# A change to a kernel

A Trainium2 kernel in raw Bass. Each change is traced through the code before it is run; then its result is given, and at the end why.

## The inputs

From the reference program:

~~~python
kernel_name = 'mk_pixart_resid_d1_seqx_r8_8ba66b'
~~~

The reference program's inputs, by name, type and shape:

~~~text
x: float32 [128, 64, 128]
cond_1024: float32 [128, 128]
ctx_1024: float32 [128, 64, 128]
L0_xcond_attn1_wq: float32 [128, 1024]
L0_xcond_attn1_wk: float32 [128, 1024]
L0_xcond_attn1_wv: float32 [128, 1024]
L0_xcond_attn1_wo: float32 [1024, 128]
L0_xcond_attn1_bo: float32 [128]
L0_xcond_attn2_wq: float32 [128, 1024]
L0_xcond_attn2_wk: float32 [128, 1024]
L0_xcond_attn2_wv: float32 [128, 1024]
L0_xcond_attn2_wo: float32 [1024, 128]
L0_xcond_attn2_bo: float32 [128]
L0_xcond_ff_w1: float32 [128, 1024]
L0_xcond_ff_b1: float32 [1024]
L0_xcond_ff_w2: float32 [512, 128]
L0_xcond_ff_b2: float32 [128]
L0_xcond_norm1_w: float32 [128, 256]
L0_xcond_norm1_b: float32 [256]
L0_xcond_norm2_w: float32 [128, 256]
L0_xcond_norm2_b: float32 [256]
L0_xcond_norm3_w: float32 [128, 256]
L0_xcond_norm3_b: float32 [256]
L0_ffn_wqkv: float32 [24, 128]
L0_ffn_w1: float32 [8, 704, 128]
L0_ffn_w2: float32 [8, 128, 352]
~~~

## The kernel

This version passes the check below. Parts that the changes do not touch are left out, as marked.

~~~python
from contextlib import ExitStack
from itertools import count
import concourse.bass as bass
from concourse import mybir
F32 = mybir.dt.float32
F32R = mybir.dt.float32r
U32 = mybir.dt.uint32
ALU = mybir.AluOpType
ACT = mybir.ActivationFunctionType
AX_X = mybir.AxisListType.X
P = 128
EPS = 1e-5
def pixart_block_moe(nc, t_in, out):
    x_d, cond_d, ctx_d = t_in["x"], t_in["cond_1024"], t_in["ctx_1024"]
    B, S, D = x_d.shape
    assert D == P and ctx_d.shape[1] == S == 64
    INNER = t_in["L0_xcond_attn1_wq"].shape[1]
    DH = 64
    H = INNER // DH
    HG = 8
    HH = HG // 2
    DFF = t_in["L0_xcond_ff_w2"].shape[0]
    FT = DFF // P
    E, F2, _ = t_in["L0_ffn_w1"].shape
    F = F2 // 2
    CT = 512
    NT = CT // P
    NC = B * S // CT
# ... lines 29 to 49 left out
    WS = 2 * F + 3 * P
# ... lines 51 to 54 left out
    with ctx:
        def sem(name):
            return ctx.enter_context(nc.semaphore(name))
        def sb(name, shape, dt=F32, where=ctx):
            return where.enter_context(nc.sbuf_tensor(name, shape, dt))
        ident = sb("ident", [P, P])
# ... lines 61 to 99 left out
        hr = tb_hr[:, 0:CT]
        tb3 = sb("tb3", [1, 4, TMX])
        n1 = CT * (GROUPS[0][1] - GROUPS[0][0]) // P
        tb1 = tb_hr[0:1, 0:E * n1].rearrange("p (e n) -> p e n", e=E)
# ... lines 104 to 116 stand in the diff
            b_o = sa("b_o", [P, 2, D])
            b_1 = sa("b_1", [P, 2 * FT])
            b_2 = sa("b_2", [P, 1])
            with ExitStack() as working:
# ... lines 121 to 138 stand in the diff
                st = sw("st", [P, NT, 6])
                lv = [sw(f"lv{k}", [P, 8 if k else 12, NT]) for k in range(4)]
                rt_o = sw("rt_o", [P, NT, E])
                mx = sw("mx", [P, 2, HG])
                sm = sw("sm", [P, NT, HG])
# ... lines 144 to 157 stand in the diff
                condT = sg("condT", [P, B])
                emb = sg("emb", [B, 3, 2 * D])
                ones = sg("ones", [1, P])
        with ExitStack() as phase_b:
# ... lines 162 to 168 stand in the diff
            wt = sbb("wt", [P, 2, 2 * F])
            wd = sbb("wd", [P, 2, 3 * P])
            ux = sbb("ux", [P, 2, 3 * P])
            yo = sbb("yo", [P, TB, D])
            tg = sbb("tg", [P, TB], U32)
# ... lines 174 to 180 stand in the diff
        ld_m, ld_n = sem("ld_m"), sem("ld_n")
        ld_b = sem("ld_b")
        su_pe, su_act, su_dve = sem("su_pe"), sem("su_act"), sem("su_dve")
        emb_w = sem("emb_w")
        ld_x, ld_c, ld_xa, ld_xn, ld_y1 = sem("ld_x"), sem("ld_c"), sem("ld_xa"), sem("ld_xn"), sem("ld_y1")
# ... lines 186 to 193 stand in the diff
        backf = sem("backf")
        y1_done, y2_done, u_done, x1_done = sem("y1_done"), sem("y2_done"), sem("u_done"), sem("x1_done")
# ... lines 196 to 203 left out
        ff_done, gel, glu, glu_hi, glu_lo = sem("ff_done"), sem("gel"), sem("glu"), sem("glu_hi"), sem("glu_lo")
# ... lines 205 to 228 left out
        def mm3(ps, w, m, first=True, last=True, add=False):
            for n, (i, j) in enumerate([(1, 0), (0, 1), (0, 0)]):
                mm = nc.tensor.matmul(ps, w(i), m(j), start=(first and n == 0), stop=(last and n == 2))
            return mm
        def f32(ap):
            return ap.bitcast(F32)
        FK = [(k, min(P, F - k * P)) for k in range(3)]
        assert sum(w for k, w in FK) == F
        WEf = WE[:].rearrange("p e f -> p (e f)")
        SR = [psum[i] for i in range(4)]
# ... lines 239 to 249 stand in the diff
            return SR[n % 4] if n < N1 else [psum[i] for i in (0, 1, 2, 4)][(n - N1) % 4]
        t_of = {t: n for n, t in enumerate(tiles)}
# ... lines 252 to 254 left out
        places = [(NC + 1, 0, HG)] * 2 + [(i, u, h) for i in (NC + 1, NC + 2) for u in range(4) for h in range(HG + 1) if (i, u) != (NC + 1, 0)]
# ... lines 256 to 276 left out
        def ok(c):
            return not isinstance(c, int) or 0 <= c < NC
        def first(c):
            return isinstance(c, int) and c == 0
        def c_last(c):
            return isinstance(c, int) and c == NC - 1
        def live(i, u):
            return ok(i) if u < 2 else ok(i - 1)
        def before(i, u):
            return (i, u - 1) if u else (i - 1, 3)
        def after(i, u):
            return (i, u + 1) if u < 3 else (i + 1, 0)
        def seq(i, u):
            if first(i):
                return u
            if isinstance(i, int) and i == NC:
                return 4 * NC - 4 + u
            return 4 * i - 2 + u
# ... lines 295 to 299 left out
            for i in range(NC - 1, NC + 3):
                body(i)
# ... lines 302 to 321 stand in the diff
                  ((None, 3, "place", pl_out),))
        def place_at(c):
            return (1, 2) if isinstance(c, int) and c > NC - 3 else (4, 5)
        def misc_free(i, u):
            return [(done, i - lag + 1) for _, lag, _, done in STAGES[u] if ok(i - lag)]
# ... lines 327 to 338 left out
        def _(sp):
            sp.dma_start(rawc[:], cond_d).then_inc(ld_n, 16)
            def load_norm(n, done):
                sp.dma_start(rawn[:, n, :], t_in[f"L0_xcond_norm{n + 1}_w"]).then_inc(done, 16)
                sp.dma_start(brow[:, n, :], t_in[f"L0_xcond_norm{n + 1}_b"].unsqueeze(0)).then_inc(done, 16)
            def store_emb(lo, hi):
                last = t_of[("E", hi - 1)]
                sp.wait_ge(su_act, last + 1)
                sp.wait_ge(su_dve, last + 1)
                sp.dma_start(emb_s[:, lo * 2 * D:hi * 2 * D], emb[:, lo:hi, :].rearrange("p n k -> p (n k)")).then_inc(emb_w, 16)
            load_norm(0, ld_n)
            sp.dma_start(x_in[:], x_v[0]).then_inc(ld_x, 16)
# ... lines 351 to 357 stand in the diff
            load_attention(0)
            for n in (1, 2):
# ... lines 360 to 364 left out
            sp.dma_start(raw1[:], t_in["L0_xcond_ff_w1"]).then_inc(ld_m, 16)
            sp.dma_start(raw2[:], t_in["L0_xcond_ff_w2"].rearrange("(t p) n -> p t n", p=P)).then_inc(ld_m, 16)
            sp.dma_start(rawr[:], t_in["L0_ffn_wqkv"]).then_inc(ld_m, 16)
            for a in range(2):
                sp.dma_start(b_o[:, a, :], t_in[f"L0_xcond_attn{a + 1}_bo"].partition_broadcast(P)).then_inc(ld_b, 16)
            sp.dma_start(b_1[:], t_in["L0_xcond_ff_b1"].rearrange("(t p) -> p t", p=P), allow_slow_non_contiguous=True).then_inc(ld_b, 16)
            sp.dma_start(b_2[:], t_in["L0_xcond_ff_b2"].unsqueeze(1)).then_inc(ld_b, 16)
# ... lines 372 to 381 left out
            def load_experts(lo, hi):
                for e in range(lo, hi):
# ... lines 384 to 386 left out
                    sp.dma_start(raw_1[:, r, 0:5, :], t_in["L0_ffn_w1"][e, 0:5 * P, :].rearrange("(j p) n -> p j n", p=P)).then_inc(ld_e[r], 16)
                    sp.dma_start(raw_1[0:2 * F - 5 * P, r, 5, :], t_in["L0_ffn_w1"][e, 5 * P:2 * F, :]).then_inc(ld_e[r], 16)
                    sp.dma_start(raw_2[:, r, :], t_in["L0_ffn_w2"][e]).then_inc(ld_e[r], 16)
# ... lines 390 to 544 left out
        def _(pe):
            pe.wait_ge(consts, 3)
            pe.wait_ge(identity, 2)
            def setup(lo, hi):
                for n, tile in enumerate(tiles):
                    if lo <= n < hi:
                        setup_tile(n, tile)
            def setup_tile(n, tile):
                ps = setup_bank(n)
                if n >= 4:
                    pe.wait_ge(su_dve, n - 3)
                if tile[0] == "T":
                    _, a, k, g = tile
# ... lines 558 to 572 stand in the diff
                elif tile[0] == "C":
                    pe.wait_ge(ld_n, 48)
                    mm = nc.tensor.transpose(ps[:, 0:B], rawc[:], ident[:])
                else:
                    pe.wait_ge(su_dve, t_of[("C",)] + 1)
# ... lines 578 to 580 left out
                    mm = nc.tensor.matmul(ps[:, 0:2 * D], ones[:], brow[:, tile[1], :], start=False, stop=True)
                mm.then_inc(su_pe, 1)
            def wait(w):
                pe.wait_ge(*w)
            def keys(i, u, h, bank):
                a, g = divmod(u, 2)
                if a == 0:
                    pe.wait_ge(hx_lo[0], i + 1)
                else:
# ... lines 590 to 638 stand in the diff
                    mm = nc.tensor.transpose(bank[:, k * P:(k + 1) * P], src(k), ident[:])
                mm.then_inc(done, 1)
# ... lines 641 to 646 left out
            def glu_up(c, f):
# ... lines 648 to 651 left out
                elif c_last(c):
                    pe.wait_ge(glu, n - 1)
                elif not (isinstance(n, int) and n < 1):
                    pe.wait_ge(glu, n)
                for bank, col in zip(glu_banks(c, f), (f * P, DFF + f * P)):
                    mm = mm3(bank[:], lambda k: W1[:, k, col:col + P], lambda k: h3[:, k, :])
                mm.then_inc(ff_done, 1)
            def glu_down(c, f):
                pe.wait_ge(glu_lo, FT * c + f + 1)
                mm3(psF[:], lambda k: W2[:, k, f, :], lambda k: glu_buffers(c, f)[1][:, k, :], first=f == 0, last=f == FT - 1).then_inc(f2_done, 1)
            def router(c):
                for t in range(NT):
                    mm = nc.tensor.matmul(psM[:, t * 3 * E:(t + 1) * 3 * E], hr[:, t * P:(t + 1) * P], WR[:], start=True, stop=True)
                mm.then_inc(rm_done, 1)
            def place(c):
                bank = psM
# ... lines 668 to 675 left out
                nc.tensor.matmul(bank[:, 0:NT * E], allone[:], mc[:].rearrange("p t e -> p (t e)"), start=False, stop=True).then_inc(pl_done, 1)
# ... lines 677 to 681 left out
            def expert_turn(e):
                r = e % RAWS
                if e == 0:
                    pe.wait_ge(sub_done, 4 * seq(NC - 1, 3) + 4)
                    pe.wait_ge(glu, FT * (NC - 2))
                pe.wait_ge(ld_e[r], 48 * (e // RAWS + 1))
                bank = expert_bank(e, 0)
                for j in range(4):
                    mm = nc.tensor.transpose(bank[:, j * P:(j + 1) * P], raw_1[:, r, j, :], ident[:])
                mm.then_inc(eu_pe, 1)
                bank = expert_bank(e, 1)
                nc.tensor.transpose(bank[:, 0:P], raw_1[:, r, 4, :], ident[:])
                nc.tensor.transpose(bank[:, P:P + 64], raw_1[0:64, r, 5, :], ident[0:64, 0:64])
                mm = nc.tensor.transpose(bank[:, P + 64:2 * P + 64], raw_2[:, r, 0:P], ident[:])
                mm.then_inc(eu_pe, 1)
                bank = expert_bank(e, 2)
                nc.tensor.transpose(bank[:, 0:P], raw_2[:, r, P:2 * P], ident[:])
                mm = nc.tensor.transpose(bank[0:F - 2 * P, P:2 * P], raw_2[:, r, 2 * P:F], ident[:])
                mm.then_inc(eu_pe, 1)
            bA, bG, bX, bY = (psum[3], psum[0]), (psum[4], psum[1]), psum[5], psum[7]
            def turn_x(n, r, nth):
# ... lines 703 to 705 left out
                nc.tensor.transpose(bX[:, 0:P], xr[:, r, 0:D], ident[:]).then_inc(xt_pe, 1)
            def up(n, r):
                b = r % 2
                used = None if isinstance(n, int) and n < 2 else n - 2
                if isinstance(n, int) and n - GLU_TILE in (0, 1):
                    pe.wait_ge(glu, FT * NC - 1 + n - GLU_TILE)
# ... lines 712 to 720 left out
            def half_up(bank, r, at):
                for k, w in FK:
                    mm = nc.tensor.matmul(bank[0:w, k * P:(k + 1) * P], wt[:, r % 2, at + k * P:at + k * P + w], xT[:, r % 2, :], start=True, stop=True)
                mm.then_inc(up_pe, 1)
            def down(n, r):
# ... lines 726 to 729 left out
                for k, w in FK:
                    mm = nc.tensor.matmul(bY[:, 0:D], ux[0:w, r % 2, k * P:(k + 1) * P], wd[0:w, r % 2, k * P:(k + 1) * P],
                                          start=k == 0, stop=k == 2)
                mm.then_inc(y_pe, 1)
# ... lines 734 to 750 left out
            def slot(i, u):
                here, last, then = live(i, u), live(*before(i, u)), live(*after(i, u))
# ... lines 753 to 772 stand in the diff
                    bank = banks[j % len(banks)]
# ... lines 774 to 783 stand in the diff
                        pe.wait_ge(f2_out, i - 2)
                    if kind == "v":
                        values(i, u, x, bank)
# ... lines 787 to 794 stand in the diff
                            wait(w)
                        stage(i - lag)
# ... lines 797 to 806 left out
                for h in range(HG):
# ... lines 808 to 822 left out
                    if u == 2 and h == 3 and ok(i - 2) and not c_last(i - 2):
                        if here:
                            pe.wait_ge(sub_done, 4 * seq(i, u) + 4)
# ... lines 826 to 834 left out
                    if glu_here and h in (1, 3, 5):
                        if here and h == 1:
                            pe.wait_ge(sub_done, 4 * seq(i, u) + 4)
# ... lines 838 to 840 left out
                    if u == 3 and ok(i - 3) and h == place_at(i - 3)[0]:
                        for w in misc_free(li, lu):
                            wait(w)
                        place(i - 3)
                    fill(i, u, h)
                    if at_glu(i, u, h):
# ... lines 847 to 865 stand in the diff
            tiles_pe(START[2] - 1, last=True)
        @block.scalar
        def _(act):
            def copy(o, i):
                return nc.scalar.activation(o, i, ACT.Copy)
            def setup(lo, hi):
                for n, tile in enumerate(tiles):
                    if lo <= n < hi:
                        setup_copy(n, tile)
            def setup_copy(n, tile):
                ps = setup_bank(n)
                act.wait_ge(su_pe, n + 1)
                if tile[0] == "T":
                    _, a, k, g = tile
                    op = copy(wT[a][k][:, 4 * g:4 * g + 2, :].rearrange("p a b -> p (a b)"), ps[:, 0:2 * P])
# ... lines 881 to 889 stand in the diff
                    op = copy(condT[:, 0:B // 2], ps[:, 0:B // 2])
                else:
                    op = copy(emb[:, tile[1], D:2 * D], ps[:, D:2 * D])
                op.then_inc(su_act, 1)
# ... lines 894 to 906 stand in the diff
            def ln_hi(c, k):
                act.wait_ge(hx[k], c + 1)
                if k != 2:
                    copy(hr if k == 3 else hf[k][:], ln_bank(c, k)[:]).then_inc(hx_hi[k], 1)
                if k in (0, 2):
                    copy((hk if k == 0 else h3)[:, 0, :], ln_bank(c, k)[:]).then_inc(hx_hi[k], 1)
            def glu_act(c, f):
# ... lines 914 to 922 left out
                nc.scalar.activation(glu_buffers(c, f)[0], glu_banks(c, f)[1][:], ACT.Gelu, bias=b_1[:, FT + f:FT + f + 1]).then_inc(gel, 1)
            def glu_split(c, f):
                n = FT * c + f
                act.wait_ge(glu, n + 1)
                if not (isinstance(n, int) and n < 1):
                    act.wait_ge(f2_done, n - 1 if c_last(c) and f else n)
                gate, halves = glu_buffers(c, f)
                copy(halves[:, 0, :], gate).then_inc(glu_hi, 1)
# ... lines 931 to 936 left out
            def out_glu(c):
                act.wait_ge(f2_done, FT * c + FT)
                if not first(c):
                    act.wait_ge(rt_done, c)
                nc.scalar.activation(oT[:], psF[:], ACT.Identity, bias=b_2[:, 0:1]).then_inc(f2_out, 1)
            def mix_out(c):
                act.wait_ge(rm_done, c + 1)
                copy(oT[:, 0:NT * 3 * E], psM[:, 0:NT * 3 * E]).then_inc(mix_cp, 1)
# ... lines 945 to 947 left out
            def rows_copy(c):
                act.wait_ge(nrm[3], c + 1)
                copy(rows[:, 1, :, 0:D], rows[:, 0, :, 0:D]).then_inc(rw_cp, 1)
# ... lines 951 to 953 left out
            def expert_copy(e):
                if e == 0:
                    act.wait_ge(st_xn, 16 * NC)
                for k, (lo, hi) in enumerate(((0, 4 * P), (4 * P, 2 * F + P), (2 * F + P, WS))):
                    act.wait_ge(eu_pe, 3 * e + k + 1)
                    copy(WE[:, e, lo:hi], psS[(3 * e + k) % 2][:, 0:hi - lo]).then_inc(eu_act, 1)
            def context(c):
                act.wait_ge(cx, c + 1)
                copy(cT[:, 0, :], psM[:]).then_inc(cx_hi, 1)
            bA, bX, bY = (psum[3], psum[0]), psum[5], psum[7]
            def copy_x(n, r):
# ... lines 965 to 967 left out
                copy(xT[:, r % 2, :], bX[:, 0:P]).then_inc(xt_cp, 1)
# ... lines 969 to 973 left out
            def copy_a(n, r):
                if not (isinstance(n, int) and n < 2):
                    act.wait_ge(up_pe, 2 * n - 3)
                copy(wt[:, r % 2, 0:F], WEf[:, bass.ds(place_of(r), F)]).then_inc(wa_cp, 1)
# ... lines 978 to 996 left out
            def fill(i, u, h):
                for n in tiles_at(i, u, h):
                    if n == 0:
                        act.wait_ge(tb_done, 1)
                        act.wait_ge(eu_act, 3 * E)
                        act.wait_ge(o_done[1], NC)
# ... lines 1003 to 1006 left out
            def tiles_act(d, last=False):
                for r in range(TB):
                    step_act(TB * d + r, r, d if r >= 1 else d - 1, last and r == TB - 1)
            def slot(i, u):
# ... lines 1011 to 1025 stand in the diff
                             (0, 3, router_exp), (8, -1, lambda c: ln_hi(c, 0))),
                         3: ((3, 3, gate_exp),)}[u]
                for h in range(HG + 1):
# ... lines 1029 to 1038 left out
                    if h < HG and then:
                        keys_hi(*after(i, u), h, bank_of(i, u, "k", h))
# ... lines 1041 to 1052 stand in the diff
            act.wait_ge(ld_b, 64)
            rounds(act, lambda i: [slot(i, u) for u in range(4)])
# ... lines 1055 to 1062 left out
        def _(dve):
# ... lines 1064 to 1067 left out
            def setup(lo, hi):
                for n, tile in enumerate(tiles):
                    if lo <= n < hi:
                        setup_rest(n, tile)
            def setup_rest(n, tile):
                ps = setup_bank(n)
                dve.wait_ge(su_act, n + 1)
# ... lines 1075 to 1084 stand in the diff
                    op = tensor(lo, ps[:].rearrange("p (a b) -> p a b", a=4), f32(hi), ALU.subtract)
                elif tile[0] == "R":
                    op = nc.vector.tensor_copy(WR[:, 2 * E:], ps[:, 2 * E:3 * E])
                elif tile[0] == "C":
                    op = nc.vector.tensor_copy(condT[:, B // 2:], ps[:, B // 2:B])
                else:
                    op = nc.vector.tensor_scalar(emb[:, tile[1], 0:D], ps[:, 0:D], 1.0, None, ALU.add)
                op.then_inc(su_dve, 1)
            def heads(ap):
                return ap.rearrange("p (h k) -> p h k", h=HG)
# ... lines 1095 to 1113 stand in the diff
                    nc.vector.bn_stats(s[:, t, :], src[:, t, :]).then_inc(stat[k], 1)
                dve.wait_ge(stat[k], z + 4)
                me, M2e, mo, M2o = s[:, :, 1], s[:, :, 2], s[:, :, 4], s[:, :, 5]
                tensor(v[:, 0, :], me, mo, ALU.add).then_inc(stat[k], 1)
                tensor(v[:, 1, :], me, mo, ALU.subtract).then_inc(stat[k], 1)
# ... lines 1119 to 1141 left out
            def ln1_mod(c):
# ... lines 1143 to 1150 left out
                tensor(h1[:], h1[:], mod[:, :, D:2 * D], ALU.add).then_inc(mods[0], 1)
            def ln_lo(c, k):
                dve.wait_ge(hx_hi[k], 2 * c + 2 if k == 0 else c + 1)
                dst = hk if k == 0 else h3
                tensor(dst[:, 1, :], ln_bank(c, k)[:], f32(dst[:, 0, :]), ALU.subtract).then_inc(hx_lo[k], 1)
            tiles3 = lambda ap: ap.rearrange("p (t d) -> p t d", t=NT)
            def after_attn1(c):
                dve.wait_ge(o_done[0], c + 1)
                dve.wait_ge(bias_done[0], c + 1)
                tensor(y1r[:], tiles3(psO[:]), y1r[:], ALU.add).then_inc(y1_done, 1)
# ... lines 1161 to 1167 left out
            def after_attn2(c):
                dve.wait_ge(o_done[1], c + 1)
                dve.wait_ge(bias_done[1], c + 1)
                tensor(y2r[:], tiles3(psO[:]), y2r[:], ALU.add).then_inc(y2_done, 1)
# ... lines 1172 to 1248 left out
            def place_out(c):
                bank = psM
# ... lines 1251 to 1353 left out
            def fill(i, u, h):
                for n in tiles_at(i, u, h):
                    if n == 0:
                        dve.wait_ge(tb_done, 1)
                        dve.wait_ge(eu_act, 3 * E)
                        dve.wait_ge(o_done[1], NC)
# ... lines 1360 to 1363 left out
            def no_pause():
                pass
# ... lines 1366 to 1371 stand in the diff
                    if here:
                        peak(i, u, p)
                    if u == 1 and p == 0 and ok(i - 3):
                        norm4(i - 3)
                    if p >= 4 - EARLY and here:
# ... lines 1377 to 1383 left out
                hooks = {0: ((1, 2, after_attn2), (5, 1, context), (7, 3, after_glu)),
                         1: ((4, 2, stats3), (6, 2, norm3), (8, -1, ln1_stats)),
                         2: ((1, 0, after_attn1), (2, 3, router_sum), (4, 3, router_dot), (3, 2, lambda c: ln_lo(c, 2)), (4, -1, ln1), (6, 2, lambda c: c_last(c) or glu_mul(c, 0)), (7, 2, lambda c: c_last(c) or glu_split_lo(c, 0)), (8, -1, lambda c: ln_lo(c, 0)), (8, 3, top_first)),
                         3: ((0, 3, top_second), (1, 3, counts), (4, 0, stats2), (place_at(i - 3)[1], 3, place_out), (6, 3, gates), (7, 0, norm2))}[u]
                if isinstance(i, int) and (i, u) == (NC, 0):
                    table_a(0, no_pause)
                    table_b(0, no_pause)
                    table_c(0, no_pause)
# ... lines 1392 to 1401 stand in the diff
                    if u == 3 and ok(i - 2) and not c_last(i - 2) and h in (3, 5, 7):
                        glu_mul(i - 2, h // 2)
                    if u == 3 and ok(i - 2) and not c_last(i - 2) and h in (4, 6, 8):
# ... lines 1405 to 1407 left out
                            stage(i - lag)
                    fill(i, u, h)
# ... lines 1410 to 1421 stand in the diff
            tensor(W2[:, 1], raw2[:], f32(W2[:, 0]), ALU.subtract).then_inc(su_dve, 1)
            rounds(dve, lambda i: [slot(i, u) for u in range(4)])
# ... lines 1424 to 1455 left out
        def _(pool):
            nc.gpsimd.memset(ident[:], 0.0).then_inc(identity, 1)
            pool.wait_ge(identity, 1)
            nc.gpsimd.affine_select(out=ident[:], in_=ident[:], compare_op=ALU.not_equal, fill=1.0, base=0,
                                    pattern=[[-1, P]], channel_multiplier=1).then_inc(identity, 1)
# ... lines 1461 to 1465 left out
            nc.gpsimd.memset(chunk_ids[:], CT).then_inc(made, 1)
# ... lines 1467 to 1471 left out
            def number(dst, pattern, start, by):
                n = [count for _, count in pattern]
                size = int(n[0] * (n[1] if len(n) > 1 else 1))
                src = iot[:, 0:size] if len(n) == 1 else iot[:, 0:size].rearrange("p (a b) -> p a b", a=n[0])
                nc.gpsimd.iota(src, pattern=pattern, base=start, channel_multiplier=by).then_inc(made, 1)
                made_n[0] += 1
                pool.wait_ge(made, made_n[0])
                nc.gpsimd.tensor_copy(dst, src).then_inc(made, 1)
# ... lines 1480 to 1492 left out
            def prob(i, u, p):
                pool.wait_ge(rec_done, 4 * seq(i, u) + p + 1)
                v = pr[:, p, :].rearrange("p (h k) -> p h k", h=HG)
                tensor(v, v, sm[:, p, :].unsqueeze(2).broadcast_to([P, HG, 64]), ALU.mult).then_inc(prob_done, 1)
# ... lines 1497 to 1521 left out
            def add_bias(c, a):
# ... lines 1523 to 1526 left out
                tensor(row[:], row[:], b_o[:, a, :].unsqueeze(1).broadcast_to([P, NT, D]), ALU.add).then_inc(bias_done[a], 1)
# ... lines 1528 to 1532 left out
            def router_sub(c):
                pool.wait_ge(rt_peak, c + 1)
                tensor(qk4, qk4, pairs(rt_max, 3), ALU.subtract).then_inc(rt_sub, 1)
# ... lines 1536 to 1589 left out
            def slot(i, u):
                here = live(i, u)
# ... lines 1592 to 1597 left out
                for h in range(HG + 1):
                    if h < NT and here:
                        prob(i, u, h)
                    for at, lag, stage in hooks:
                        if at == h and ok(i - lag):
# ... lines 1603 to 1608 stand in the diff
            ln1_rstd(0)
            rounds(pool, lambda i: [slot(i, u) for u in range(4)])
# ... lines 1611 to 1629 left out
def kernel(**inputs):
# ... lines 1631 to 1635 left out
    arrays, t_in = {}, {}
    for name in _INS:
        a = _np.ascontiguousarray(inputs[name])
        arrays[f"in_{name}_dram"] = a
        t_in[name] = nc.dram_tensor(f"in_{name}_dram", a.shape, _mybir.dt.from_np(a.dtype), kind="ExternalInput").ap()
# ... lines 1641 to 1644 left out
~~~

## The check

Each version is built for the chip and then run in the instruction-level simulator with its race detector on. The run must end, and the outputs must be finite and agree with the reference within bounds. A version can fail by a data race, a semaphore race, a deadlock, NaN or inf, wrong values, a read of memory that it has not written, or a refusal by the build. The simulator fills memory that was never written with NaN and refuses most reads of bytes that still belong to an earlier tile. The race detector takes semaphore waits and drains, with what follows from them, as order. Queue order serves between TensorE's matmuls and transposes, except in the row-tile case below; on another engine it does not order a compute instruction's write after an earlier compute instruction's read, whatever the distance. It also counts as data races, when nothing orders them, two engines on one PSUM bank and 32-partition quadrant, reads included; two matmuls from different row tiles of one tiling mode into one bank and quadrant; and two Pool instructions in which different Q7 cores both read or both write the same 16 partitions, the cores being counted from each operand's start partition. A wait on an engine's compute instruction covers its earlier compute instructions. Most reads of SBUF or PSUM bytes last written under another tensor's name are refused, padding included.

## Change 1, to the kernel above

~~~diff
--- before.py
+++ after.py
@@ -104,13 +104,13 @@
         with ExitStack() as phase_a:
             def sa(name, shape, dt=F32):
                 return sb(name, shape, dt, phase_a)
-            M0, V0 = sa("M0", [P, 2, H, D], F32R), sa("V0", [P, 2, H, D], F32R)
+            M0, WV0, WO0 = sa("M0", [P, 2, H, D], F32R), sa("WV0", [P, 2, INNER], F32R), sa("WO0", [P, H // 2, D])
             hk = sa("hk", [P, 2, CT], F32R)
             hf0 = sa("hf0", [P, CT])
             x_in = sa("x_in", [P, NT, D])
             h1 = sa("h1", [P, NT, D])
-            M1, V1 = sa("M1", [P, 2, H, D], F32R), sa("V1", [P, 2, H, D], F32R)
-            Mw, Vw = [M0, M1], [V0, V1]
+            M1, WV1, WO1 = sa("M1", [P, 2, H, D], F32R), sa("WV1", [P, 2, INNER], F32R), sa("WO1", [P, H // 2, D])
+            Mw, WV, WO = [M0, M1], [WV0, WV1], [WO0, WO1]
             W1 = sa("W1", [P, 2, 2 * DFF], F32R)
             W2 = sa("W2", [P, 2, FT, D], F32R)
             WR = sa("WR", [P, 3 * E])
@@ -121,18 +121,19 @@
                 def sw(name, shape, dt=F32):
                     return sb(name, shape, dt, working)
                 kp = sw("kp", [P, HG, CT])
-                vp = sw("vp", [P, 2 * NT, CT])
+                vp = sw("vp", [P, NT, CT])
+                os = sw("os", [P, HH, CT])
                 pr = sw("pr", [P, NT, CT])
                 pt = sw("pt", [P, NT, CT])
                 hf = [hf0, sw("hf1", [P, CT])]
                 cT = sw("cT", [P, 2, CT], F32R)
                 c_in = sw("c_in", [P, NT, D])
-                mod = sw("mod", [P, NT, 2 * D])
                 h3 = sw("h3", [P, 2, CT], F32R)
                 tmp = sw("tmp", [P, NT, D])
                 res = sw("res", [P, NT, D])
                 y1r = sw("y1r", [P, NT, D])
                 y2r = sw("y2r", [P, NT, D])
+                mod = sw("mod", [P, NT, 2 * D])
                 gl = sw("gl", [P, 2, CT], F32R)
                 oT = sw("oT", [P, CT])
                 htm = sw("htm", [P, NT, D])
@@ -144,14 +145,15 @@
             with ExitStack() as staging:
                 def sg(name, shape, dt=F32):
                     return sb(name, shape, dt, staging)
-                raw, rawo = [], []
-                for a in range(2):
-                    raw.append([sg(f"raw{a}{k}", [P, INNER]) for k in range(3)])
-                    rawo.append(sg(f"rawo{a}", [P, H // 2, D]))
+                raw, wT = [[], []], [[], []]
+                raw[0] += [sg("raw00", [P, INNER]), sg("raw01", [P, INNER])]
+                wT[0] += [sg("wT00", [P, H // 2, P]), sg("wT01", [P, H // 2, P])]
+                raw[0].append(sg("raw02", [P, INNER]))
+                raw[1] += [sg(f"raw1{k}", [P, INNER]) for k in range(3)]
+                wT[1] += [sg(f"wT1{k}", [P, H // 2, P]) for k in range(2)]
                 raw1 = sg("raw1", [P, 2 * DFF])
                 raw2 = sg("raw2", [P, FT, D])
                 rawr = sg("rawr", [3 * E, D])
-                wT = [[sg(f"wT{a}{k}", [P, H // 2, P]) for k in range(3)] for a in range(2)]
                 rawn = sg("rawn", [P, 3, 2 * D])
                 brow = sg("brow", [1, 3, 2 * D])
                 rawc = sg("rawc", [B, D])
@@ -162,7 +164,7 @@
             def sbb(name, shape, dt=F32):
                 return sb(name, shape, dt, phase_b)
             WE = sbb("WE", [P, E, WS])
-            skip = sbb("skip", [P, 8 * H * D + 3 * CT + 2 * NT * D - E * WS + 4 * DFF + 2 * FT * D + 2 * D + 64 + 32])
+            skip = sbb("skip", [P, 5 * H * D + 4 * INNER + 3 * CT + 2 * NT * D - E * WS + 4 * DFF + 2 * FT * D + 2 * D + 64 + 32])
             xr = sbb("xr", [P, TB, RW])
             xT = sbb("xT", [P, 2, P])
             sl = sbb("sl", [P, 2, 3 * P])
@@ -174,7 +176,8 @@
             cb = [[sbb(f"cb{q}{k}", [P, NT * D]) for k in range(3)] for q in range(4)]
         psum = [ctx.enter_context(nc.psum_tensor(f"ps{i}", [P, CT], F32)) for i in range(8)]
         psS, psM, psT, psF, psO = psum[0:2], psum[2], psum[3:6], psum[6], psum[7]
-        RINGS = ([psS[0], *psT, psF, psS[1]], [psS[0], *psT, psF, psS[1]], [psF, *psT], [psT[2], psT[0], psT[1]])
+        TURNED, WEIGHED, SCORED = [*psT, psS[0]], [*psT, psS[1]], [psS[0], *psT]
+        RINGS = ([*psT, *psS, psF], [*psT, *psS, psF], [*psT, psF], [*psT])
         FIRST_KEYS = [psum[5], psum[6], psum[3]]
         consts, identity = sem("consts"), sem("identity")
         ld_w = [sem(f"ld_w{a}") for a in range(2)]
@@ -186,8 +189,11 @@
         ld_mod = [sem(f"ld_mod{n}") for n in range(3)]
         s_done, max_done, sub_done, exp_done = sem("s_done"), sem("max_done"), sem("sub_done"), sem("exp_done")
         sum_done, rec_done, prob_done = sem("sum_done"), sem("rec_done"), sem("prob_done")
-        T_done, pt_done = sem("T_done"), sem("pt_done")
-        v_done, vp_even, vp_odd = sem("v_done"), sem("vp_even"), sem("vp_odd")
+        T_done, pt_act, pt_dve = sem("T_done"), sem("pt_act"), sem("pt_dve")
+        wv_hi, wv_lo = sem("wv_hi"), sem("wv_lo")
+        v_done, vp_done = sem("v_done"), sem("vp_done")
+        w_done, os_done = sem("w_done"), sem("os_done")
+        seen = sem("seen")
         k_done, kp_done = sem("k_done"), sem("kp_done")
         o_done = [sem(f"o_done{a}") for a in range(2)]
         bias_done = [sem(f"bias_done{a}") for a in range(2)]
@@ -239,11 +245,10 @@
         tiles = [("C",), ("E", 0)]
         NE = len(tiles)
         def attention_tiles(a):
-            return ([("T", a, k, g) for k in range(3) for g in range(H // 8)]
-                    + [("M", a, g) for g in range(H // 4)] + [("V", a, g) for g in range(H // 4)])
+            return ([("T", a, k, g) for k in range(2) for g in range(H // 8)]
+                    + [("M", a, g) for g in range(H // 4)])
         tiles += attention_tiles(0)
         N1 = len(tiles)
-        NV = N1 - H // 4
         tiles += attention_tiles(1) + [("E", 1), ("E", 2), ("R",)]
         NSU = len(tiles)
         def setup_bank(n):
@@ -302,20 +307,21 @@
         def k_count(i, u, h):
             return HG * seq(i, u) + h + 1
         EARLY = 2
-        def v_count(i, u, s):
-            return 2 * NT * seq(i, u) + s + 1
+        def v_count(i, u, t):
+            return NT * seq(i, u) + t + 1
         def products(i, u):
-            return ([("v", s) for s in range(2 * NT)] if live(i, u) else []) + ([("k", h) for h in range(HG)] if live(*after(i, u)) else [])
+            return ([("v", t) for t in range(NT)] if live(i, u) else []) + ([("k", h) for h in range(HG)] if live(*after(i, u)) else [])
         def bank_of(i, u, kind, x):
             return RINGS[u][products(i, u).index((kind, x)) % len(RINGS[u])]
         def emptied(i, u, kind, x):
-            return [(vp_even, v_count(i, u, x)), (vp_odd, v_count(i, u, x))] if kind == "v" else [(kp_done, k_count(*after(i, u), x))]
+            return [(vp_done, v_count(i, u, x))] if kind == "v" else [(kp_done, k_count(*after(i, u), x))]
         def left_in(i, u, bank):
             made = [at for at in products(i, u) if bank_of(i, u, *at) is bank]
             return emptied(i, u, *made[-1]) if made else []
-        def half_of(s):
-            t, e = divmod(s, 2)
-            return t, slice(64 * e, 64 * e + 64)
+        def turned(i, u, p):
+            return (pt_dve if p % 2 else pt_act), 2 * seq(i, u) + p // 2 + 1
+        def weighed(i, u, b):
+            return os_done, 4 * seq(i, u) + b + 1
         STAGES = (((2, 1, "ln2", hx_hi[1]), (4, 1, "context", cx_lo), (6, 3, "backf", x1_done)),
                   ((4, 3, "ln4", hx_hi[3]), (7, 3, "router", mix_cp)),
                   ((2, 2, "ln3", hx_lo[2]), (6, -1, "ln1", hx_lo[0])),
@@ -351,7 +357,7 @@
             def load_attention(a):
                 for k, n in enumerate(("wq", "wk", "wv")):
                     sp.dma_start(raw[a][k][:], t_in[f"L0_xcond_attn{a + 1}_{n}"]).then_inc(ld_w[a], 16)
-                sp.dma_start(rawo[a][:], t_in[f"L0_xcond_attn{a + 1}_wo"].rearrange("(t p) n -> p t n", p=P)).then_inc(ld_w[a], 16)
+                sp.dma_start(WO[a][:], t_in[f"L0_xcond_attn{a + 1}_wo"].rearrange("(t p) n -> p t n", p=P)).then_inc(ld_w[a], 16)
             def load_mod(c, n):
                 for s in range(2):
                     sp.dma_start(mod[64 * s:64 * s + 64], emb_v[c, n, s].partition_broadcast(64)).then_inc(ld_mod[n], 16)
@@ -558,15 +564,13 @@
                     pe.wait_ge(ld_w[a], 64)
                     for i in range(4):
                         mm = nc.tensor.transpose(ps[:, i * P:(i + 1) * P], raw[a][k][:, (4 * g + i) * P:(4 * g + i + 1) * P], ident[:])
-                elif tile[0] in "MV":
-                    kind, a, g = tile
-                    pe.wait_ge(su_dve, t_of[("T", a, 2, 1)] + 1)
+                elif tile[0] == "M":
+                    _, a, g = tile
+                    pe.wait_ge(su_dve, t_of[("T", a, 1, 1)] + 1)
                     for i in range(4):
                         h = 8 * (g // 2) + 2 * i + g % 2
                         lo = 64 * (h % 2)
-                        w = wT[a][1 if kind == "M" else 2][lo:lo + 64, h // 2, :]
-                        m = wT[a][0][lo:lo + 64, h // 2, :] if kind == "M" else rawo[a][lo:lo + 64, h // 2, :]
-                        mm = nc.tensor.matmul(ps[:, i * P:(i + 1) * P], w, m, start=True, stop=True)
+                        mm = nc.tensor.matmul(ps[:, i * P:(i + 1) * P], wT[a][1][lo:lo + 64, h // 2, :], wT[a][0][lo:lo + 64, h // 2, :], start=True, stop=True)
                 elif tile[0] == "R":
                     pe.wait_ge(ld_m, 112)
                     mm = nc.tensor.transpose(ps[:, 0:3 * E], rawr[:], ident[0:3 * E, 0:3 * E])
@@ -590,49 +594,64 @@
                     pe.wait_ge(cx_lo, i)
                 src = hk if a == 0 else cT
                 mm3(bank[:], lambda k: Mw[a][:, k, g * HG + h, :], lambda k: src[:, k, :]).then_inc(k_done, 1)
-            def values(i, u, s, bank):
+            def values(i, u, t, bank):
                 a, g = divmod(u, 2)
-                t, e = divmod(s, 2)
-                heads = slice(HG * g + HH * e, HG * g + HH * e + HH)
                 src = hk if a == 0 else cT
-                mm3(bank[:], lambda k: src[:, k, t * P:(t + 1) * P],
-                    lambda k: Vw[a][:, k, heads, :].rearrange("p h d -> p (h d)")).then_inc(v_done, 1)
+                mm3(bank[:], lambda k: src[:, k, t * P:(t + 1) * P], lambda k: WV[a][:, k, g * CT:(g + 1) * CT]).then_inc(v_done, 1)
+            def turn(i, u, p):
+                for w in left_in(i, u, TURNED[p]):
+                    wait(w)
+                pe.wait_ge(prob_done, 4 * seq(i, u) + p + 1)
+                for k in range(4):
+                    mm = nc.tensor.transpose(TURNED[p][:, k * P:(k + 1) * P], pr[:, p, k * P:(k + 1) * P], ident[:])
+                mm.then_inc(T_done, 1)
+            def weigh(i, u, pair):
+                if pair == 0:
+                    pe.wait_ge(vp_done, v_count(i, u, NT - 1))
+                    wait(turned(i, u, 0))
+                    wait(turned(i, u, 1))
+                else:
+                    for w in left_in(i, u, WEIGHED[3]):
+                        wait(w)
+                for t in range(NT):
+                    if pair == 0 and t > 1:
+                        wait(turned(i, u, t))
+                    if t == 0 or pair == 0 and t > 1:
+                        pe.sem_inc(seen, 1)
+                    for j in range(2):
+                        for odd in range(2):
+                            h = 4 * pair + 2 * j + odd
+                            g, c = divmod(h, HH)
+                            for e in range(2):
+                                keep = slice(64 * e, 64 * e + 64)
+                                mm = nc.tensor.matmul(WEIGHED[2 * pair + e][64 * odd:64 * odd + 64, 256 * j + 64 * t:256 * j + 64 * t + 64], vp[keep, t, 64 * h:64 * h + 64],
+                                                      pt[keep, t, c * P + 64 * g:c * P + 64 * g + 64], start=True, stop=True)
+                mm.then_inc(w_done, 1)
             def scores(i, u, p):
-                n = 4 * seq(i, u) + p
                 if p == 0:
                     pe.wait_ge(kp_done, k_count(i, u, HG - 1))
                     if u == 2:
                         pe.wait_ge(hx_hi[1], i)
-                if not (isinstance(n, int) and n < 2):
-                    pe.wait_ge(sub_done, n - 1)
+                elif live(*before(i, u)):
+                    wait(weighed(*before(i, u), p - 1))
+                bank = SCORED[p][:].rearrange("p (c s k) -> p c s k", c=HH, s=2)
                 for s in range(2):
                     cols = slice(p * P + 64 * s, p * P + 64 * s + 64)
-                    mm = nc.tensor.matmul(psS[p % 2][64 * s:64 * s + 64, :].rearrange("p (h k) -> p h k", h=HG),
-                                          hf[u // 2][:, cols], kp[:, :, cols], start=True, stop=True)
+                    for g in range(2):
+                        mm = nc.tensor.matmul(bank[64 * g:64 * g + 64, :, s, :], hf[u // 2][:, cols], kp[:, HH * g:HH * g + HH, cols], start=True, stop=True)
                 mm.then_inc(s_done, 1)
-            def turn(i, u, p):
-                n = 4 * seq(i, u) + p
-                for w in left_in(i, u, psT[p]) if p < 3 else [(pt_done, n - 2)]:
-                    wait(w)
-                pe.wait_ge(prob_done, n + 1)
-                for k in range(4):
-                    mm = nc.tensor.transpose(psT[p % 3][:, k * P:(k + 1) * P], pr[:, p, k * P:(k + 1) * P], ident[:])
-                mm.then_inc(T_done, 1)
-            def weigh(i, u, p):
-                n = 4 * seq(i, u) + p
+            def project(i, u, j):
                 a, g = divmod(u, 2)
-                if p == 0 and u == 0 and ok(i - 2):
+                if j == 0 and u == 0 and ok(i - 2):
                     pe.wait_ge(y2_done, i - 1)
-                if p == 0 and u == 2:
+                if j == 0 and u == 2:
                     pe.wait_ge(y1_done, i + 1 if ok(i) else NC)
-                pe.wait_ge(pt_done, n + 1)
-                pe.wait_ge(vp_even, v_count(i, u, 2 * p + 1))
-                pe.wait_ge(vp_odd, v_count(i, u, 2 * p + 1))
-                for m in range(4):
-                    for s in range(2):
-                        mm = nc.tensor.matmul(psO[64 * s:64 * s + 64, p * D:(p + 1) * D], pt[:, p, m * P + 64 * s:m * P + 64 * s + 64],
-                                              vp[:, 2 * p + s, m * D:(m + 1) * D], start=(g == 0 and p == 0 and m == 0), stop=(g == 1 and p == NT - 1 and m == 3))
-                if g == 1 and p == NT - 1:
+                if j % 2 == 0:
+                    wait(weighed(i, u, j + 1))
+                for t in range(NT):
+                    mm = nc.tensor.matmul(psO[:, t * D:(t + 1) * D], os[:, j, t * P:(t + 1) * P], WO[a][:, HH * g + j, :],
+                                          start=(g == 0 and j == 0 and t == 0), stop=(g == 1 and j == HH - 1 and t == NT - 1))
+                if g == 1 and j == HH - 1:
                     mm.then_inc(o_done[a], 1)
             def turn4(bank, done, src):
                 for k in range(4):
@@ -753,20 +772,22 @@
                 li, lu = before(i, u)
                 if last:
                     for p in range(NT):
+                        if p == NT - 1 and u == 3 and ok(i - 2) and not c_last(i - 2):
+                            pe.wait_ge(glu, FT * (i - 2) + 1)
+                        if p == NT - 1 and u == 0 and ok(i - 3):
+                            pe.wait_ge(glu, FT * (i - 2))
                         turn(li, lu, p)
                 if u == 0 and ok(i - 3) and not c_last(i - 3):
                     glu_down(i - 3, FT - 1)
+                if last:
+                    for pair in range(2):
+                        weigh(li, lu, pair)
                 if here:
-                    if u == 3 and ok(i - 2):
-                        pe.wait_ge(glu, FT * (i - 2) + 1)
-                    if u == 0 and ok(i - 3):
-                        pe.wait_ge(glu, FT * (i - 2))
-                    scores(i, u, 0)
-                for p in range(NT):
-                    if here and p < NT - 1:
-                        scores(i, u, p + 1)
-                    if last:
-                        weigh(li, lu, p)
+                    for p in range(NT):
+                        scores(i, u, p)
+                if last:
+                    for j in range(HH):
+                        project(li, lu, j)
                 def product(kind, x):
                     made, banks = products(i, u), RINGS[u]
                     j = made.index((kind, x))
@@ -774,10 +795,8 @@
                     if j >= len(banks):
                         for w in emptied(i, u, *made[j - len(banks)]):
                             wait(w)
-                    elif bank in psT and last:
-                        pe.wait_ge(pt_done, 4 * seq(li, lu) + (4, 2, 3)[psT.index(bank)])
-                    elif bank in psS and here:
-                        pe.wait_ge(sub_done, 4 * seq(i, u) + 3 + psS.index(bank))
+                    elif bank in SCORED and here:
+                        pe.wait_ge(sub_done, 4 * seq(i, u) + SCORED.index(bank) + 1)
                     elif bank in psS and isinstance(i, int) and i == NC:
                         pe.wait_ge(eu_act, 3 * E)
                     elif bank is psF and u < 2 and ok(i - 3):
@@ -787,8 +806,8 @@
                     else:
                         keys(*after(i, u), x, bank)
                 if here:
-                    for s in range(2 * NT):
-                        product("v", s)
+                    for t in range(NT):
+                        product("v", t)
                 def misc(lag, stage, evacuated=None):
                     if ok(i - lag):
                         for w in misc_free(i, u)[:evacuated] if evacuated else misc_free(li, lu):
@@ -847,19 +866,17 @@
                         for f in range(FT - 2, FT):
                             glu_down(NC - 1, f)
                 fill(i, u, HG)
-            setup(0, NV)
+            setup(0, N1)
             pe.wait_ge(mods[0], 2)
             turn4(ln_bank(0, 0), hx[0], lambda t: h1[:, t, :])
-            setup(NV, N1)
-            pe.wait_ge(su_dve, NV)
+            pe.wait_ge(su_dve, N1)
             for h in range(HG):
-                if h == 2:
-                    pe.wait_ge(su_dve, N1)
                 if h >= len(FIRST_KEYS):
                     pe.wait_ge(kp_done, h + 1 - len(FIRST_KEYS))
                 keys(0, 0, h, FIRST_KEYS[h % len(FIRST_KEYS)])
             setup(N1, NSU)
             pe.wait_ge(su_dve, NSU)
+            pe.wait_ge(wv_lo, 2)
             rounds(pe, lambda i: [slot(i, u) for u in range(4)])
             with pe.Fori(EARLY_TILES // TB, START[2] - 1) as d:
                 tiles_pe(d)
@@ -881,9 +898,6 @@
                 elif tile[0] == "M":
                     _, a, g = tile
                     op = copy(Mw[a][:, 0, 8 * (g // 2) + g % 2:8 * (g // 2) + 8:2, :], ps[:].rearrange("p (a b) -> p a b", a=4))
-                elif tile[0] == "V":
-                    _, a, g = tile
-                    op = copy(Vw[a][:, 0, HH * g:HH * g + HH, :], ps[:].rearrange("p (a b) -> p a b", a=HH))
                 elif tile[0] == "R":
                     op = copy(WR[:, 0:2 * E], ps[:, 0:2 * E])
                 elif tile[0] == "C":
@@ -894,13 +908,17 @@
             def exp(i, u, p):
                 act.wait_ge(sub_done, 4 * seq(i, u) + p + 1)
                 nc.scalar.activation(pr[:, p, :], pr[:, p, :], ACT.Exp, scale=SCALE).then_inc(exp_done, 1)
-            def turn_hi(i, u, p):
+            def turn_out(i, u, p):
                 act.wait_ge(T_done, 4 * seq(i, u) + p + 1)
-                copy(pt[:, p, :], psT[p % 3][:]).then_inc(pt_done, 1)
-            def values_hi(i, u, s):
-                t, rows_to = half_of(s)
-                act.wait_ge(v_done, v_count(i, u, s))
-                copy(vp[rows_to, 2 * t, :], bank_of(i, u, "v", s)[0:64, :]).then_inc(vp_even, 1)
+                copy(pt[:, p, :], TURNED[p][:]).then_inc(pt_act, 1)
+            def weighed_out(i, u, b):
+                pair, e = divmod(b, 2)
+                act.wait_ge(w_done, 2 * seq(i, u) + pair + 1)
+                to = os[:, 2 * pair:2 * pair + 2, :].rearrange("p j (t e q) -> p j t e q", t=NT, e=2)[:, :, :, e, :]
+                copy(to, WEIGHED[b][:].rearrange("p (j t q) -> p j t q", j=2, t=NT)).then_inc(os_done, 1)
+            def values_out(i, u, t):
+                act.wait_ge(v_done, v_count(i, u, t))
+                copy(vp[:, t, :], bank_of(i, u, "v", t)[:]).then_inc(vp_done, 1)
             def keys_hi(i, u, h, bank):
                 act.wait_ge(k_done, k_count(i, u, h))
                 copy(kp[:, h, :], bank[:]).then_inc(kp_done, 1)
@@ -1011,15 +1029,18 @@
                 here, last, then = live(i, u), live(*before(i, u)), live(*after(i, u))
                 li, lu = before(i, u)
                 if last:
-                    for p in range(NT):
-                        turn_hi(li, lu, p)
+                    for p in (0, 2):
+                        turn_out(li, lu, p)
                 if u == 0 and ok(i - 3):
                     out_glu(i - 3)
+                if last:
+                    for b in range(4):
+                        weighed_out(li, lu, b)
                 if here:
                     for p in range(NT):
                         exp(i, u, p)
-                    for s in range(2 * NT):
-                        values_hi(i, u, s)
+                    for t in range(NT):
+                        values_out(i, u, t)
                 hooks = {0: ((3, 1, lambda c: ln_hi(c, 1)), (5, 1, context)),
                          1: ((5, 3, lambda c: ln_hi(c, 3)), (6, 3, rows_copy), (8, 3, mix_out)),
                          2: ((3, 2, lambda c: ln_hi(c, 2)), (5, 2, lambda c: c_last(c) or glu_act(c, 0)), (6, 2, lambda c: c_last(c) or glu_split(c, 0)),
@@ -1041,12 +1062,16 @@
                     if isinstance(i, int) and (i, u) == (NC, 0) and h < HG:
                         expert_copy(h)
                     fill(i, u, h)
-            setup(0, NV)
+            def split_values(a):
+                act.wait_ge(ld_w[a], 64)
+                copy(WV[a][:, 0, :], raw[a][2][:]).then_inc(wv_hi, 1)
+            setup(0, N1)
             ln_hi(0, 0)
-            setup(NV, N1)
+            split_values(0)
             for h in range(HG):
                 keys_hi(0, 0, h, FIRST_KEYS[h % len(FIRST_KEYS)])
             setup(N1, NSU)
+            split_values(1)
             act.wait_ge(ld_m, 112)
             copy(W1[:, 0, :], raw1[:]).then_inc(su_act, 1)
             copy(W2[:, 0], raw2[:]).then_inc(su_act, 1)
@@ -1075,10 +1100,6 @@
                 if tile[0] == "T":
                     _, a, k, g = tile
                     op = nc.vector.tensor_copy(wT[a][k][:, 4 * g + 2:4 * g + 4, :].rearrange("p a b -> p (a b)"), ps[:, 2 * P:])
-                elif tile[0] == "V":
-                    _, a, g = tile
-                    hi, lo = (Vw[a][:, k, HH * g:HH * g + HH, :] for k in range(2))
-                    op = tensor(lo, ps[:].rearrange("p (a b) -> p a b", a=HH), f32(hi), ALU.subtract)
                 elif tile[0] == "M":
                     _, a, g = tile
                     hi, lo = (Mw[a][:, k, 8 * (g // 2) + g % 2:8 * (g // 2) + 8:2, :] for k in range(2))
@@ -1095,19 +1116,18 @@
             def peak(i, u, p):
                 n = 4 * seq(i, u) + p
                 dve.wait_ge(s_done, n + 1)
-                nc.vector.tensor_reduce(mx[:, p % 2, :], heads(psS[p % 2][:]), AX_X, ALU.max).then_inc(max_done, 1)
+                nc.vector.tensor_reduce(mx[:, p % 2, :], heads(SCORED[p][:]), AX_X, ALU.max).then_inc(max_done, 1)
                 dve.wait_ge(max_done, n + 1)
-                tensor(heads(pr[:, p, :]), heads(psS[p % 2][:]), mx[:, p % 2, :].unsqueeze(2).broadcast_to([P, HG, 64]), ALU.subtract).then_inc(sub_done, 1)
+                tensor(heads(pr[:, p, :]), heads(SCORED[p][:]), mx[:, p % 2, :].unsqueeze(2).broadcast_to([P, HG, 64]), ALU.subtract).then_inc(sub_done, 1)
             def total(i, u, p):
                 n = 4 * seq(i, u) + p
                 dve.wait_ge(exp_done, n + 1)
                 nc.vector.tensor_reduce(sm[:, p, :], heads(pr[:, p, :]), AX_X, ALU.add).then_inc(sum_done, 1)
                 dve.wait_ge(sum_done, n + 1)
                 nc.vector.reciprocal(sm[:, p, :], sm[:, p, :]).then_inc(rec_done, 1)
-            def values_odd(i, u, s):
-                t, rows_to = half_of(s)
-                dve.wait_ge(v_done, v_count(i, u, s))
-                nc.vector.tensor_copy(vp[rows_to, 2 * t + 1, :], bank_of(i, u, "v", s)[64:128, :]).then_inc(vp_odd, 1)
+            def turn_out(i, u, p):
+                dve.wait_ge(T_done, 4 * seq(i, u) + p + 1)
+                nc.vector.tensor_copy(pt[:, p, :], TURNED[p][:]).then_inc(pt_dve, 1)
             def ln_stats(k, c, src):
                 z, v, s = 12 * c, lv[k], st
                 for t in range(NT):
@@ -1366,6 +1386,9 @@
             def slot(i, u):
                 here, last, then = live(i, u), live(*before(i, u)), live(*after(i, u))
                 li, lu = before(i, u)
+                if last:
+                    for p in (1, 3):
+                        turn_out(li, lu, p)
                 for p in range(NT):
                     if u == 2 and p == 2 and ok(i - 3):
                         router_peak(i - 3)
@@ -1392,10 +1415,7 @@
                     table_d(0, no_pause)
                 if here:
                     total(i, u, 2)
-                    values_odd(i, u, 0)
                     total(i, u, 3)
-                    for s in range(1, 2 * NT):
-                        values_odd(i, u, s)
                 for h in range(HG + 1):
                     if at_glu(i, u, h):
                         glu_rows(NC - 1)
@@ -1410,12 +1430,16 @@
             setup(0, NE)
             ln1_stats(0)
             ln1_norm(0)
-            setup(NE, NV - H // 4)
+            def split_values(a):
+                dve.wait_ge(wv_hi, a + 1)
+                tensor(WV[a][:, 1, :], raw[a][2][:], f32(WV[a][:, 0, :]), ALU.subtract).then_inc(wv_lo, 1)
+            setup(NE, N1 - H // 4)
             ln1_mod(0)
-            setup(NV - H // 4, NV)
+            setup(N1 - H // 4, N1)
             ln_lo(0, 0)
-            setup(NV, N1)
+            split_values(0)
             setup(N1, NSU)
+            split_values(1)
             dve.wait_ge(su_act, NSU + 1)
             tensor(W1[:, 1, :], raw1[:], f32(W1[:, 0, :]), ALU.subtract).then_inc(su_dve, 1)
             dve.wait_ge(su_act, NSU + 2)
@@ -1603,6 +1627,7 @@
                             stage(i - lag)
                     for n in tiles_at(i, u, h):
                         if n == 0:
+                            pool.wait_ge(o_done[1], NC)
                             tag(0, 0, 0)
                             tag(1, 1, 0)
                         step_pool(n, n % TB, n // TB, (n + 2) // TB)
~~~

### Trace

**Step 1. The hunks.**
- Phase A: `V0`/`V1` give way to `WV` (split Wv) and `WO` (raw Wo).
- Working: `vp` halves, `os` is added, `mod` moves behind `y2r`.
- Staging: `rawo` goes, `wT` keeps k = 0, 1, and the order changes.
- `skip` is resized.
- New bank lists `TURNED`, `WEIGHED`, `SCORED`; `RINGS` is reordered.
- Semaphores: `pt_act/pt_dve`, `wv_hi/wv_lo`, `vp_done`, `w_done`, `os_done`, `seen`.
- Setup drops the "V" tiles and `NV`.
- PE: `values`, `turn`, `weigh`, `scores`, `project`, slot order and product waits.
- ACT: `turn_out`, `weighed_out`, `values_out`, `split_values`.
- DVE: `turn_out` for p = 1, 3, and its half of the split.
- Pool: a wait on `o_done[1]` at tile 0.

**Step 2. SBUF layout, in fp32 words.** HG = 8 and two groups give H = 16, INNER = 1024. Phase A's attention weights are 2·(4096 + 2048 + 1024) = 14336 = 5·H·D + 4·INNER, as in `skip`. The prefix M0, WV0, WO0, hk, hf0 ends at 8704. The slices in `load_experts` and `expert_turn` fit 2F = 704, so WS = 1088, and E = 8 makes WE 8704.
Does WE overwrite something live? `expert_copy` runs in slot (NC,0). `WO0`'s last reader is `project(NC-1,1,·)`, run in (NC-1,2); `hf0` and `hk` serve only u < 2. `eu_pe` follows these on PE, and a wait on it covers them.

**Step 3. Staging over working.** `kp` is words 0–4096, exactly raw00, raw01, wT00, wT01. ACT first writes it after `k_done`, which follows `pe.wait_ge(su_dve, N1)`, so all T and M readers are done. `raw02` and `raw10` lie under `vp`, `raw11` and `raw12` under `os`. `values` runs after `pe.wait_ge(wv_lo, 2)`, so both split readers have finished before `vp` is written. `pr` covers wT10/wT11, consumed before `su_dve >= NSU`. `pt` covers raw1, raw2 and rawr; T_done depends on Pool's prob and so on DVE's totals, issued after the W1/W2 splits.
`mod` at 17408 lies beyond staging, which ends near 14.5k if DFF = 512. Can the load into `c_in` (13824–14336) meet `emb`, now near 13.6k–14.4k, while its store reads it? The deciding SP lines are left out, so this remains a residual risk.

**Step 4. Setup counts.** N1 = 2 + 4 + 4 = 10. The M wait names `("T", a, 1, 1)`, which exists for g = 0, 1. DVE covers 0–2, 2–6, 6–10, then N1 to NSU, with no gap. ACT does `ln_hi(0,0)`, which needs PE's `turn4`, issued after setup 0–10; DVE's `ln1_mod` precedes M tiles 6–9, and no wait there points back to later PE work. `split_values(0)` needs only `ld_w[0] >= 64`, four DMAs including `WO`. PE also passes that 64, in T tiles, before any `project`. FIRST_KEYS banks 5, 6, 3 follow `su_dve >= 10`.

**Step 5. Values of the mathematics.** Scores put head 4g+c at partitions 64g, columns (c, s, k). Each transpose of block c yields partitions (s, k), columns c·128 + (g, q). `weigh` reads `pt[keep, t, c*P+64*g...]` with `g, c = divmod(h, HH)`, as laid out, and V as `vp[keep, t, 64*h...]`. Output is partition 64·odd + d, column 256j + 64t + q, bank 2·pair + e. `weighed_out` puts it at `os[:, 2*pair+j, t, e, q]`. `project` uses rows of WO tile 4g+j, heads 8g+2j and 8g+2j+1. These agree with `h = 4*pair + 2*j + odd`. The first `project` matmul alone clears psO; later columns find bits clear and overwrite, then accumulate. Weighing and scoring do not accumulate, so clearing bits, which the Trainium skill's PSUM page says leaves data intact, is harmless.

**Step 6. Row tiles.** `weigh` has K = 64 at partition 0 or 64. Do two row tiles share a bank? Pair 0 uses psum3 for e = 0 and psum4 for e = 1; pair 1 uses psum5 and psum1. Each bank sees one row tile. Before t = 0, 2, 3 a `pe.sem_inc(seen, 1)` follows the waits, so they precede both row tiles. Nothing waits on `seen`.

**Step 7. Banks through one slot.** `TURNED` is psum 3, 4, 5, 0. `left_in` waits for the last products there; for lu = 2, 3, psum0 is not in the ring, but its scores were read before prob_done. GLU may hold psum0/1: the moved waits `glu >= FT*(i-2)+1` at u = 3 and `FT*(i-2)` at u = 0 precede turn 3. ACT copies psum 3 and 5, DVE psum 4 and 0.
Weigh pair 0 waits for turned 0, 1 and later 2, 3, so psum5 is clear for pair 1; psum1 waits via `left_in`. Scores p = 1, 2, 3 wait weighed 0, 1, 2, exactly psum 3, 4, 5; p = 0 uses psum0 after turned 3. Products wait `sub_done` at `SCORED.index + 1`; psum1 is freed by `project`'s wait on weighed 3.
Does psF's later last use, product 11 at u = 2, meet GLU down? `scores(i,3,0)` waits for all eight kp_done before those matmuls.

**Step 8. Edge slots.** (0,2): here is false, the last slot is (0,1); its products are only four values, and `left_in` returns `vp_done`. (0,3): keys for (1,0) reuse psT with no wait, but (0,2)'s `project` waited on all four weighed copies. (NC,0): expert banks psum0/1 are free through turned 3 and weighed 3. (NC,2): last is false; the banks hold (NC,1)'s keys, whose kp_done is awaited before the scores.

**Step 9. WAR and deadlock.** `vp`, `pt`, `os` and `pr` are rewritten only after `v_done`, `T_done`, `w_done` or `s_done` events later than the PE reads. Could DVE's leading `turn_out` block its own supply? It needs prob_done of the previous slot, fed by totals 2 and 3, which DVE issued there. Turn 3's glu wait is met by `glu_mul` in an earlier DVE slot. ACT's `out_glu` follows `turn_out`, and PE's last `glu_down` lies between turns and weighs: the same order. No cycle appears.

**Step 10. Phase B overlay.** Expert tile buffers lie over `kp` and `vp`. ACT and DVE wait `o_done[1] >= NC` at tile 0, and the added Pool wait covers `tag` and later Pool steps; the last project comes before that count. The early tile buffers start near the beginning of working, well before the shifted `h3` at 14336 for the evident tile sizes.

**Step 11. Weighing.** No printed line gives a fault. The riskiest new access is the weigh of two row tiles into reused PSUM banks; `WEIGHED[2 * pair + e]` and the turned waits close it. The unseen `c_in` load over `emb` keeps some doubt. The forecast is a pass.

Verdict before the run: it passes the check (chance of passing: 76 in 100).

### Result

The version passed the check. It also gave the right result on a Trainium2 chip.

## Why change 1 passed

A near version failed with a data race:

~~~text
PsumBankConflict: PSUM bank conflict (core 0): PE WRITE(ps3) and the earlier PE WRITE(ps3) both use PSUM bank 3, partitions 0-31, and nothing orders them: the earlier instruction is PE instruction #169 and engine PE is only synchronized with PE instructions through #160. PSUM collision: two Tensor Engine matmuls from different row tiles (stationary operands at SBUF partitions 0 and 64, tiling mode 64x64) write the same PSUM bank quadrant (partitions 0-63 and 0-63) without ordering. The PE array runs different row tiles of one tiling mode concurrently; on trn2 this is NRT error 1004 (PSUM_COLLISION) at 4 or more fp32 columns per matmul and silently wrong sums at 1-2 columns.
[cut]
~~~

From that version to this one (the hunks that bear on the fault; 3 others are left out):

~~~diff
--- before.py
+++ after.py
@@ -320,6 +321,6 @@
         def turned(i, u, p):
             return (pt_dve if p % 2 else pt_act), 2 * seq(i, u) + p // 2 + 1
-        def weighed(i, u, j):
-            return os_done, HH * seq(i, u) + j + 1
+        def weighed(i, u, b):
+            return os_done, 4 * seq(i, u) + b + 1
         STAGES = (((2, 1, "ln2", hx_hi[1]), (4, 1, "context", cx_lo), (6, 3, "backf", x1_done)),
                   ((4, 3, "ln4", hx_hi[3]), (7, 3, "router", mix_cp)),
@@ -617,13 +617,13 @@
                     if pair == 0 and t > 1:
                         wait(turned(i, u, t))
-                    if pair == 0 and t > 0 or t == 0:
-                        pe.wait_ge(identity, 2)
-                    for flip in range(2):
+                    if t == 0 or pair == 0 and t > 1:
+                        pe.sem_inc(seen, 1)
+                    for j in range(2):
                         for odd in range(2):
-                            for e, j in ((flip, j0), (1 - flip, j1)):
+                            h = 4 * pair + 2 * j + odd
+                            g, c = divmod(h, HH)
+                            for e in range(2):
                                 keep = slice(64 * e, 64 * e + 64)
-                                h = 2 * j + odd
-                                g, c = divmod(h, HH)
-                                mm = nc.tensor.matmul(WEIGHED[j][64 * odd:64 * odd + 64, t * P + 64 * e:t * P + 64 * e + 64], vp[keep, t, 64 * h:64 * h + 64],
+                                mm = nc.tensor.matmul(WEIGHED[2 * pair + e][64 * odd:64 * odd + 64, 256 * j + 64 * t:256 * j + 64 * t + 64], vp[keep, t, 64 * h:64 * h + 64],
                                                       pt[keep, t, c * P + 64 * g:c * P + 64 * g + 64], start=True, stop=True)
                 mm.then_inc(w_done, 1)
@@ -647,5 +647,6 @@
                 if j == 0 and u == 2:
                     pe.wait_ge(y1_done, i + 1 if ok(i) else NC)
-                wait(weighed(i, u, j))
+                if j % 2 == 0:
+                    wait(weighed(i, u, j + 1))
                 for t in range(NT):
                     mm = nc.tensor.matmul(psO[:, t * D:(t + 1) * D], os[:, j, t * P:(t + 1) * P], WO[a][:, HH * g + j, :],
@@ -911,7 +912,9 @@
                 act.wait_ge(T_done, 4 * seq(i, u) + p + 1)
                 copy(pt[:, p, :], TURNED[p][:]).then_inc(pt_act, 1)
-            def weighed_out(i, u, j):
-                act.wait_ge(w_done, 2 * seq(i, u) + j // 2 + 1)
-                copy(os[:, j, :], WEIGHED[j][:]).then_inc(os_done, 1)
+            def weighed_out(i, u, b):
+                pair, e = divmod(b, 2)
+                act.wait_ge(w_done, 2 * seq(i, u) + pair + 1)
+                to = os[:, 2 * pair:2 * pair + 2, :].rearrange("p j (t e q) -> p j t e q", t=NT, e=2)[:, :, :, e, :]
+                copy(to, WEIGHED[b][:].rearrange("p (j t q) -> p j t q", j=2, t=NT)).then_inc(os_done, 1)
             def values_out(i, u, t):
                 act.wait_ge(v_done, v_count(i, u, t))
~~~

The likeliest place to break was `weigh`. Its stationary slice `vp[keep, t, ...]` starts at partition 0 for e = 0 and 64 for e = 1, so the two matmuls use different row tiles.

The rule comes from the message and the Trainium skill's PSUM page. TensorE order does not protect two row tiles of one tiling mode that write one bank and quadrant, and the chip does not arbitrate.

The near version wrote `WEIGHED[j]`. With `((flip, j0), (1 - flip, j1))`, j = 0 met e = 0 and then e = 1, both in `WEIGHED[0]`, which is psum3. For the same `odd` both used the same 64 partitions, with no wait between them. That fits the message: ps3, SBUF partitions 0 and 64, PE #169 synchronized only through #160. The loop iteration is likely, since the message names no source line.

Here `WEIGHED[2 * pair + e]` gives e = 0 psum3 and psum5, and e = 1 psum4 and psum1. Each bank gets one row tile per weighing. The old column choice by e moves into `weighed_out`, whose `[:, :, :, e, :]` interleaves the halves into `os`. `weighed` still counts four copies a slot, now one per bank b, and `project` waits for `j + 1` at even j.

The chip run agrees; no chip run of the near version is shown.

The trace in hindsight. Step 6 decided it: "Each bank sees one row tile", the very fault of the near version. One slip and one omission. Step 6, "Before t = 0, 2, 3": true for pair 0; pair 1 increments `seen` at t = 0 only. Step 3, "`pt` covers raw1, raw2 and rawr": with its DFF = 512 these take 1024 + 512 + 128 = 1664 of 2048 words, so 384 words of `rawn` lie there too. Neither moves the forecast. Step 3's `c_in` over `emb`, step 7's GLU banks and step 10's "evident tile sizes" rest on left-out lines. The pass settles the `c_in` doubt for the simulator; step 6's reading of `sem_inc` stays an inference.

To carry over. When TensorE matmuls are split so that K = 64 operands start at partitions 0 and 64, list the PSUM bank and output partitions for each row tile, and check that no bank and quadrant receives both, in one tiling mode, without a wait that covers the earlier matmul or a drain between.
